# A change to a kernel

A Trainium2 kernel in raw Bass for eight cores. Each change is traced through the code before it is run; then its result is given, and at the end why.

## The inputs

The reference program's inputs, by name, type and shape, before any split over the cores:

~~~text
x: float32 [16, 128, 1024]
ctx_4096: float32 [16, 128, 1024]
L0_xattn_Wq: float32 [1024, 1024]
L0_xattn_bq: float32 [1024]
L0_xattn_Wk: float32 [1024, 256]
L0_xattn_bk: float32 [256]
L0_xattn_Wv: float32 [1024, 256]
L0_xattn_bv: float32 [256]
L0_xattn_Wo: float32 [1024, 1024]
L0_xattn_bo: float32 [1024]
L0_ffn_kernel: bool [1024, 1024]
L0_ffn_scale: float32 []
~~~

## The kernel

This version passes the check below.

~~~python
import concourse.bass as bass
from concourse import mybir
F32 = mybir.dt.float32
F32R = mybir.dt.float32r
F16 = mybir.dt.float16
ALU = mybir.AluOpType
ACT = mybir.ActivationFunctionType
AX = mybir.AxisListType.X
N_CORES = 8
N_BATCH = 16
NB = N_BATCH // N_CORES
P = 128
D = 1024
KC = D // P
TOK = NB * P
HD = 32
NKV = 8
G = 4
U4 = P // HD
J = NKV // U4
KV = NKV * HD
HI, LO = 0, 1
TERMS = ((HI, HI), (HI, LO), (LO, HI))
EPS = 1e-5
SOFTMAX_SCALE = float(HD) ** -0.5
P_EXC = 0.8
N_EXC = round(D * P_EXC)
INHIBIT = -4.0
FFN_UP = 256.0
HALF = D // 2
KVX = TOK + 2 * KV
RAW = 6
PR = 4
N_COLS = J * G + J + KV + 1
KB = 1024
WQ_PAIRS = KC // 2
KVX_CUT = TOK + KV
C_BK, C_BV, C_SCALE = J * G, J * G + J, J * G + J + KV
WQ0_AFTER = (6, 7, 7, 7)
def raw_order():
    order = []
    for k in range(KC):
        order += [("kvx", k, 0, KVX_CUT), ("kvx", k, KVX_CUT, KVX)] if k == 0 else [("kvx", k, 0, KVX)]
        order += [("wq", 0, pair) for pair in range(WQ_PAIRS) if WQ0_AFTER[pair] == k]
    order += [("wq", 1, pair) for pair in range(WQ_PAIRS)] + [("wo", k) for k in range(KC)]
    return order
RAW_CHUNKS = raw_order()
C_WQ1 = RAW_CHUNKS.index(("wq", 1, 0))
C_WO = RAW_CHUNKS.index(("wo", 0))
GROUPS = tuple((b, j) for j in range(J) for b in range(NB))
UNITS = tuple((b, j, u) for b, j in GROUPS for u in range(U4))
N_UNIT = len(UNITS)
FFN_COLS = (((0, HALF), (HALF, D)), ((0, HALF), (HALF, D - P), (D - P, D)))
FFN_FIRST = (0, len(FFN_COLS[0]))
N_WARM = 17
SP_STEPS = (
    ("load_x", 0), ("load_raw", 0), ("load_raw", 1), ("load_raw", 2), ("load_raw", 3), ("load_x", 1),
    ("load_raw", 4), ("load_raw", 5), ("load_raw", 6), ("load_raw", 7), ("load_raw", 9), ("load_raw", 8),
    ("load_cols",), ("load_raw", 10), ("load_raw", 11), ("load_raw", 12), ("load_raw", 13), ("load_raw", 14),
    ("load_raw", 15), ("load_raw", 16), ("load_raw", 17), ("load_raw", 18), ("load_raw", 19), ("load_raw", 20),
    ("turn_v",), ("load_raw", 21), ("load_bo",), ("load_raw", 22), ("load_raw", 23), ("load_raw", 24),
    ("store", 0, 0), ("store", 0, 1), ("store", 1, 0), ("store", 1, 1), ("store", 1, 2),)
POOL_STEPS = (
    ("inv_std", 0), ("split_lo", 3, 0, 1), ("inv_std", 1), ("scale_consts",), ("split_lo", 8, 0, 2),
    ("split_lo", 12, 1, 2), ("split_lo", 13, 0, 2), ("split_lo", 14, 1, 2), ("split_lo", 16, 1, 2),
    ("split_lo", 16, 0, 2), ("split_lo", 17, 1, 2), ("normalise", 0), ("normalise", 1), ("normalise", 2),
    ("normalise", 3), ("split_lo", 17, 0, 2), ("split_lo", 19, 0, 2), ("normalise", 4), ("normalise", 5),
    ("normalise", 6), ("normalise", 7), ("split_lo", 18, 0, 2), ("split_lo", 19, 1, 2), ("normalise", 8),
    ("normalise", 9), ("normalise", 10), ("normalise", 11), ("load_ffn",), ("normalise", 12), ("normalise", 13),
    ("normalise", 14), ("normalise", 15), ("add_bo", 0), ("add_bo", 1), ("inv_std", 2), ("inv_std", 3),)
ACT_STEPS = (
    ("split_hi", 0), ("split_hi", 1), ("split_hi", 2), ("split_hi", 3), ("xt_out", 0), ("split_hi", 4),
    ("split_hi", 5), ("split_hi", 6), ("split_hi", 7), ("split_hi", 9), ("split_hi", 8), ("xt_out", 1),
    ("k_out", 0), ("split_hi", 10), ("split_hi", 11), ("k_out", 1), ("split_hi", 12), ("split_hi", 13),
    ("split_hi", 14), ("q_out", 0, 0), ("split_hi", 15), ("q_out", 0, 1), ("q_out", 0, 2), ("split_hi", 16),
    ("q_out", 0, 3), ("split_hi", 17), ("exps", 0), ("exps", 1), ("exps", 2), ("q_out", 1, 0), ("exps", 3),
    ("q_out", 1, 1), ("split_hi", 19), ("split_hi", 18), ("exps", 4), ("exps", 5), ("exps", 6), ("exps", 7),
    ("y_out", 0), ("q_out", 1, 2), ("q_out", 1, 3), ("split_hi", 20), ("exps", 8), ("exps", 9), ("exps", 10),
    ("exps", 11), ("y_out", 1), ("split_hi", 21), ("split_hi", 23), ("exps", 12), ("exps", 13), ("y_out", 2),
    ("split_hi", 22), ("exps", 14), ("split_hi", 24), ("exps", 15), ("y_out", 3), ("x2t_out", 0),
    ("x2t_out", 1),)
DVE_STEPS = (
    ("x_stats", 0), ("x_norm", 0), ("split_lo", 0, 0, 1), ("split_lo", 1, 0, 1), ("split_lo", 2, 0, 1),
    ("x_stats", 1), ("split_lo", 4, 0, 1), ("split_lo", 5, 0, 1), ("x_norm", 1), ("split_lo", 6, 0, 1),
    ("xt_out", 0), ("split_lo", 7, 0, 1), ("split_lo", 9, 0, 1), ("xt_out", 1), ("split_lo", 8, 1, 2),
    ("split_lo", 10, 0, 1), ("split_lo", 11, 1, 2), ("split_lo", 11, 0, 2), ("v_out", 0),
    ("split_lo", 12, 0, 2), ("split_lo", 14, 0, 2), ("split_lo", 15, 0, 2), ("split_lo", 13, 1, 2),
    ("v_out", 1), ("split_lo", 15, 1, 2), ("row_max", 0), ("row_max", 1), ("row_max", 2), ("recip", 0),
    ("row_max", 3), ("recip", 1), ("recip", 2), ("turn_p", 0), ("recip", 3), ("turn_p", 1), ("turn_p", 2),
    ("row_max", 4), ("row_max", 5), ("turn_p", 3), ("recip", 4), ("row_max", 6), ("row_max", 7), ("recip", 5),
    ("split_lo", 18, 1, 2), ("recip", 6), ("turn_p", 4), ("turn_p", 5), ("recip", 7), ("turn_p", 6),
    ("y_out", 0), ("turn_p", 7), ("row_max", 8), ("row_max", 9), ("split_lo", 20, 0, 2), ("recip", 8),
    ("row_max", 10), ("row_max", 11), ("recip", 9), ("split_lo", 20, 1, 2), ("recip", 10), ("turn_p", 8),
    ("turn_p", 9), ("recip", 11), ("y_out", 1), ("turn_p", 10), ("turn_p", 11), ("row_max", 12),
    ("split_lo", 21, 1, 2), ("row_max", 13), ("split_lo", 23, 0, 2), ("recip", 12), ("row_max", 14),
    ("recip", 13), ("split_lo", 21, 0, 2), ("y_out", 2), ("row_max", 15), ("split_lo", 22, 1, 2),
    ("split_lo", 22, 0, 2), ("split_lo", 24, 0, 2), ("recip", 14), ("turn_p", 12), ("recip", 15),
    ("split_lo", 23, 1, 2), ("turn_p", 13), ("turn_p", 14), ("turn_p", 15), ("split_lo", 24, 1, 2),
    ("x2_out", 0, 0), ("y_out", 3), ("x2_out", 0, 1), ("x2_stats", 0), ("x2_norm", 0), ("x2t_out", 0),
    ("x2_out", 1, 0), ("x2_out", 1, 1), ("x2_stats", 1), ("ffn_out", 0, 0), ("x2_norm", 1), ("x2t_out", 1),
    ("ffn_out", 0, 1), ("ffn_out", 1, 0), ("ffn_out", 1, 1), ("ffn_out", 1, 2),)
PE_STEPS = (
    ("transpose_x", 0), ("kv_chunk", 0), ("kv_chunk", 1), ("kv_chunk", 2), ("kv_chunk", 3), ("kv_chunk", 4),
    ("kv_chunk", 5), ("transpose_x", 1), ("kv_chunk", 6), ("kv_chunk", 7), ("q_steps", 0, 2, 0, 1),
    ("q_steps", 0, 1, 0, 1), ("q_steps", 0, 3, 0, 2), ("q_steps", 0, 2, 1, 2), ("q_steps", 0, 1, 1, 3),
    ("q_steps", 0, 3, 2, 3), ("q_steps", 0, 2, 2, 3), ("q_steps", 0, 0, 0, 2), ("q_steps", 0, 3, 3, 4),
    ("q_steps", 0, 0, 2, 5), ("q_steps", 0, 2, 3, 4), ("q_steps", 0, 1, 3, 5), ("q_steps", 0, 2, 4, 5),
    ("q_steps", 0, 0, 5, 7), ("q_steps", 0, 1, 5, 6), ("q_steps", 0, 0, 7, 8), ("q_steps", 0, 1, 6, 7),
    ("q_steps", 0, 2, 5, 6), ("q_steps", 0, 1, 7, 8), ("q_steps", 0, 2, 6, 8), ("q_steps", 0, 3, 4, 8),
    ("scores", 0), ("q_steps", 1, 0, 0, 2), ("q_steps", 1, 1, 0, 2), ("q_steps", 1, 0, 2, 4),
    ("q_steps", 1, 1, 2, 3), ("q_steps", 1, 0, 4, 7), ("q_steps", 1, 1, 3, 5), ("q_steps", 1, 0, 7, 8),
    ("q_steps", 1, 1, 5, 8), ("q_steps", 1, 2, 0, 2), ("scores", 1), ("q_steps", 1, 2, 2, 5),
    ("q_steps", 1, 3, 0, 1), ("q_steps", 1, 2, 5, 6), ("q_steps", 1, 3, 1, 3), ("attend", 0),
    ("q_steps", 1, 2, 6, 7), ("q_steps", 1, 3, 3, 4), ("q_steps", 1, 2, 7, 8), ("q_steps", 1, 3, 4, 8),
    ("scores", 2), ("project", 0, 0, 0, 1), ("attend", 1), ("project", 0, 1, 0, 1), ("project", 0, 0, 1, 2),
    ("project", 0, 1, 1, 2), ("project", 0, 0, 2, 3), ("project", 0, 1, 2, 3), ("scores", 3),
    ("project", 0, 1, 3, 4), ("project", 0, 0, 3, 4), ("attend", 2), ("project", 1, 0, 0, 3),
    ("project", 1, 1, 0, 1), ("project", 0, 1, 4, 5), ("project", 1, 1, 1, 2), ("project", 1, 0, 3, 4),
    ("project", 0, 0, 4, 7), ("project", 0, 1, 5, 6), ("project", 0, 0, 7, 8), ("project", 0, 1, 6, 7),
    ("project", 1, 1, 2, 3), ("attend", 3), ("project", 1, 1, 3, 4), ("project", 0, 1, 7, 8),
    ("project", 1, 1, 4, 5), ("project", 1, 0, 4, 5), ("project", 1, 1, 5, 7), ("project", 1, 0, 5, 7),
    ("transpose_x2", 0), ("project", 1, 0, 7, 8), ("project", 1, 1, 7, 8), ("ffn", 0, 0, 13),
    ("transpose_x2", 1), ("ffn", 0, 13, 16), ("ffn", 1, 0, 24),)
def nth(table, *step):
    at = table.index(step)
    return sum(other[0] == step[0] for other in table[:at + 1])
def wait(engine, semaphore, count):
    if count > 0:
        engine.wait_ge(semaphore, count)
def attention_ffn(nc, kvx, x, wq, cols, wo, bo, ffn_w, out):
    base = (nc.sbuf_base + 31) // 32 * 32
    R_KVX = base
    R_WQ0 = R_KVX + KC * 2 * KVX * 4
    R_WQ1 = R_WQ0 + 32 * KB
    R_XT = R_WQ1 + 32 * KB
    R_QY = R_XT + 16 * KB
    R_X = R_QY + 16 * KB
    R_PT = R_X + 8 * KB
    R_X2 = R_PT + 8 * KB
    R_RAW = R_X2 + 8 * KB
    R_END = R_RAW + RAW * 4 * KB
    def at(name, shape, dtype, offset):
        return nc.alloc_sbuf_tensor_at(name, shape, dtype, offset=offset)
    cursor = [R_END]
    def const(name, shape, dtype):
        size = 4
        for s in shape[1:]:
            size *= s
        t = at(name, shape, dtype, cursor[0])
        cursor[0] += (size + 31) // 32 * 32
        return t
    kvx_s = at("kvx_s", [P, KC, 2, KVX], F32R, R_KVX)
    wq_s = [at(f"wq_s{j}", [P, WQ_PAIRS, 2, 2, G * P], F32R, r) for j, r in enumerate((R_WQ0, R_WQ1))]
    xt = at("xt", [P, KC, 2, TOK], F32R, R_XT)
    qy = at("qy", [P, J, G, 2, TOK], F32R, R_QY)
    q_s = at("q_s", [P, J, G, 2, TOK], F32, R_QY)
    x_norm_s = [at(f"x_norm{b}", [P, D], F32, R_X + b * 4 * KB) for b in range(NB)]
    pr = [at(f"pr{i}", [P, G, P], F32, R_X + i * 2 * KB) for i in range(PR)]
    pt = [at(f"pt{i}", [P, U4, G, P], F32, r) for i, r in enumerate((R_PT, R_KVX + 40 * KB))]
    raw = [at(f"raw{i}", [P, D], F32, R_RAW + i * 4 * KB) for i in range(RAW)]
    kvx_raw = [at(f"kvx_raw{k}", [P, KVX], F32, R_WQ1 + k * KVX * 4) for k in range(KC)]
    WO_A = 5
    wo_a = at("wo_a", [P, WO_A, 2, D], F32R, R_KVX)
    wo_b = at("wo_b", [P, KC - WO_A, 2, D], F32R, R_WQ0)
    ffn_s = at("ffn_s", [P, KC, D], F16, R_WQ1 + 16 * KB)
    x2 = [at(f"x2_{b}", [P, D], F32, R_X2 + b * 4 * KB) for b in range(NB)]
    xn2 = [at(f"xn2_{b}", [P, D], F32, R_WQ1 + (8 + b * 4) * KB) for b in range(NB)]
    bo_s = at("bo_s", [P, D], F32, R_WQ0 + 24 * KB)
    xnt = [at(f"xnt{b}", [P, 2, KC, P], F16, R_XT + b * 4 * KB) for b in range(NB)]
    v_s = const("v_s", [P, NB, KV], F32)
    v_turned = const("v_turned", [P, U4 - 1, NB, KV], F32)
    k_s = const("k_s", [P, J, TOK], F32)
    ident = const("ident", [P, P], F32)
    cols_s = const("cols_s", [P, N_COLS], F32)
    scale_d = const("scale_d", [P, 1], F32)
    minus_half = const("minus_half", [P, 1], F32)
    st = const("st", [P, 2, 6], F32)
    mv = [const(f"mv{i}", [P, 2], F32) for i in range(2)]
    ve = [const(f"ve{i}", [P, 1], F32) for i in range(2)]
    rstd = [const(f"rstd{i}", [P, 1], F32) for i in range(2)]
    bq_d = const("bq_d", [P, J * G], F32)
    rstd_inh = [const(f"rstd_inh{i}", [P, 1], F32) for i in range(2)]
    nb = [const(f"nb{i}", [P, G], F32) for i in range(U4)]
    sums = [const(f"sums{i}", [P, G], F32) for i in range(2)]
    rsum = [const(f"rsum{i}", [P, G], F32) for i in range(2)]
    assert cursor[0] <= nc.sbuf_usable_end, (cursor[0], nc.sbuf_usable_end)
    y_banks = nc.alloc_psum_tensor("bank6", [P, 2, HALF], F32)
    bank = [nc.alloc_psum_tensor(f"bank{i}", [P, HALF], F32)[:, :] for i in range(6)] + [
        y_banks[:, i, :] for i in range(2)]
    k_bank, v_bank, x_t = bank[0:2], bank[2:4], bank[6:8]
    q_bank = [bank[4:8], [bank[4], bank[5], bank[4], bank[5]]]
    score = bank[0:U4]
    o_bank = [[bank[4], bank[5]], [bank[0], bank[1]]]
    x2t_bank = [[bank[2], bank[3]], [bank[6], bank[7]]]
    ffn_bank = [[bank[4], bank[5]], [bank[2], bank[3], bank[0]]]
    def sem(name):
        return nc.alloc_semaphore(name)
    kvx_loaded = [sem(f"kvx_loaded{i}") for i in range(KC + 1)]
    raw_loaded = [sem(f"raw_loaded{i}") for i in range(RAW)]
    x_loaded = [sem(f"x_loaded{b}") for b in range(NB)]
    out_stored = [sem(f"out_stored{b}") for b in range(NB)]
    const_loaded, bo_loaded, ffn_loaded = sem("const_loaded"), sem("bo_loaded"), sem("ffn_loaded")
    const_made = sem("const_made")
    raw_hi, raw_lo_dve, raw_lo_pool = sem("raw_hi"), sem("raw_lo_dve"), sem("raw_lo_pool")
    kv_done, k_ready, v_ready = sem("kv_done"), sem("k_ready"), sem("v_ready")
    ln_stat, ln_var, ln_ve, ln_rstd, ln_inh = (
        sem("ln_stat"), sem("ln_var"), sem("ln_ve"), sem("ln_rstd"), sem("ln_inh"))
    xn_ready, xt_done, xt_hi, xt_ready = sem("xn_ready"), sem("xt_done"), sem("xt_hi"), sem("xt_ready")
    q_done, q_ready = sem("q_done"), sem("q_ready")
    qk_done, neg_max_ready = sem("qk_done"), sem("neg_max_ready")
    exp_done, rsum_ready, prob_ready = sem("exp_done"), sem("rsum_ready"), sem("prob_ready")
    v_moved, pt_ready, pv_half, pv_done = sem("v_moved"), sem("pt_ready"), sem("pv_half"), sem("pv_done")
    y_hi, y_ready = sem("y_hi"), sem("y_ready")
    xbo_ready, o_done, x2_ready = sem("xbo_ready"), sem("o_done"), sem("x2_ready")
    xn2_ready, x2t_done, x2t_hi, x2t_ready = (
        sem("xn2_ready"), sem("x2t_done"), sem("x2t_hi"), sem("x2t_ready"))
    ffn_done, out_ready = sem("ffn_done"), sem("out_ready")
    N_CONST_MADE = 5
    def raw_part(i, part):
        chunk = RAW_CHUNKS[i]
        if chunk[0] == "kvx":
            _, k, c0, c1 = chunk
            return kvx_s[:, k, part, c0:c1], kvx_raw[k][:, c0:c1]
        slot = raw[slot_use(i) % RAW]
        if chunk[0] == "wq":
            _, j, pair = chunk
            return wq_s[j][:, pair, part, :, :].rearrange("p k c -> p (k c)"), slot[:, :]
        return wo_part(chunk[1], part), slot[:, :]
    def slot_use(i):
        return sum(c[0] != "kvx" for c in RAW_CHUNKS[:i])
    def kvx_count(i):
        return sum(c[0] == "kvx" for c in RAW_CHUNKS[:i])
    def slot_chunk(u):
        return [i for i, c in enumerate(RAW_CHUNKS) if c[0] != "kvx"][u]
    def wo_part(k, part):
        return wo_a[:, k, part, :] if k < WO_A else wo_b[:, k - WO_A, part, :]
    def lo_count(table, i, part):
        pieces = [step for step in table if step[0] == "split_lo"]
        return max((n + 1 for n, (_, chunk, h, halves) in enumerate(pieces)
                    if chunk == i and (part is None or halves == 1 or h == part)), default=0)
    def wait_split(engine, *chunks, part=None):
        wait(engine, raw_lo_pool, max(lo_count(POOL_STEPS, i, part) for i in chunks))
        wait(engine, raw_lo_dve, max(lo_count(DVE_STEPS, i, part) for i in chunks))
    def q_count(j, g):
        return j * G + g + 1
    block = nc.Block()
    with block:
        @block.sync
        def _(sp):
            def load_x(b):
                sp.dma_start(x2[b][:, :], x[b * P:(b + 1) * P, :]).then_inc(x_loaded[b], 16)
            def load_cols():
                sp.dma_start(cols_s[:, :], cols).then_inc(const_loaded, 16)
            def load_raw(i):
                if RAW_CHUNKS[i][0] == "kvx":
                    _, k, c0, c1 = RAW_CHUNKS[i]
                    sp.dma_start(kvx_raw[k][:, c0:c1], kvx[k, :, c0:c1]).then_inc(kvx_loaded[kvx_count(i)], 16)
                else:
                    u = slot_use(i)
                    if u >= RAW:
                        wait_split(sp, slot_chunk(u - RAW))
                    src = wq[RAW_CHUNKS[i][1], RAW_CHUNKS[i][2]] if i < C_WO else wo[RAW_CHUNKS[i][1]]
                    sp.dma_start(raw[u % RAW][:, :], src).then_inc(raw_loaded[u % RAW], 16)
            def turn_v():
                sp.wait_ge(v_ready, NB)
                for t in range(1, U4):
                    cut = P - t * HD
                    sp.dma_start(v_turned[0:cut, t - 1, :, :], v_s[P - cut:P, :, :]).then_inc(v_moved, 16)
                    sp.dma_start(v_turned[cut:P, t - 1, :, :], v_s[0:P - cut, :, :]).then_inc(v_moved, 16)
            def load_bo():
                sp.wait_ge(q_done, G)
                sp.dma_start(bo_s[:, :], bo.partition_broadcast(P)).then_inc(bo_loaded, 16)
            def store(b, i):
                c0, c1 = FFN_COLS[b][i]
                sp.wait_ge(out_ready, FFN_FIRST[b] + i + 1)
                sp.dma_start(out[b * P:(b + 1) * P, c0:c1], x2[b][:, c0:c1]).then_inc(out_stored[b], 16)
            for step, *i in SP_STEPS:
                if step == "load_x":
                    load_x(*i)
                elif step == "load_cols":
                    load_cols()
                elif step == "load_raw":
                    load_raw(*i)
                elif step == "turn_v":
                    turn_v()
                elif step == "load_bo":
                    load_bo()
                elif step == "store":
                    store(*i)
            for b in range(NB):
                sp.wait_ge(out_stored[b], len(FFN_COLS[b]) * 16)
        @block.gpsimd
        def _(pool):
            pool.memset(ident[:, :], 0.0).then_inc(const_made, 1)
            pool.memset(minus_half[:, :], -0.5).then_inc(const_made, 1)
            pool.wait_ge(const_made, 2)
            pool.affine_select(out=ident[:, :], in_=ident[:, :], compare_op=ALU.not_equal, fill=1.0,
                               base=0, pattern=[[-1, P]], channel_multiplier=1).then_inc(const_made, 1)
            def inv_std(i):
                pool.wait_ge(ln_ve, i + 1)
                pool.tensor_tensor(rstd[i % NB][:, :], ve[i % NB][:, :], minus_half[:, :],
                                   ALU.pow).then_inc(ln_rstd, 1)
            def split_lo(i, h, halves):
                lo, whole = raw_part(i, LO)
                hi, _ = raw_part(i, HI)
                width = whole.shape[1] // halves
                cols = slice(h * width, (h + 1) * width)
                pool.wait_ge(raw_hi, nth(ACT_STEPS, "split_hi", i))
                pool.tensor_tensor(lo[:, cols], whole[:, cols], hi[:, cols].bitcast(F32),
                                   ALU.subtract).then_inc(raw_lo_pool, 1)
            def scale_consts():
                pool.wait_ge(const_loaded, 16)
                pool.tensor_scalar(scale_d[:, :], cols_s[:, C_SCALE:C_SCALE + 1], 1.0 / FFN_UP, None,
                                   ALU.mult).then_inc(const_made, 1)
                pool.tensor_scalar(bq_d[:, :], cols_s[:, 0:J * G], SOFTMAX_SCALE, None,
                                   ALU.mult).then_inc(const_made, 1)
            def normalise(n):
                pool.wait_ge(rsum_ready, n + 1)
                pool.tensor_tensor(pr[n % PR][:, :, :], pr[n % PR][:, :, :],
                                   rsum[n % 2][:, :].unsqueeze(2).broadcast_to([P, G, P]),
                                   ALU.mult).then_inc(prob_ready, 1)
            def add_bo(b):
                pool.wait_ge(bo_loaded, 16)
                pool.wait_ge(xn_ready, b + 1)
                pool.tensor_tensor(x2[b][:, :], x2[b][:, :], bo_s[:, :], ALU.add).then_inc(xbo_ready, 1)
            def load_ffn():
                pool.wait_ge(q_done, J * G)
                pool.dma_start(ffn_s[:, :, :], ffn_w.rearrange("(k p) n -> p k n", p=P)).then_inc(ffn_loaded, 16)
            for step, *i in POOL_STEPS:
                if step == "split_lo":
                    split_lo(*i)
                elif step == "inv_std":
                    inv_std(*i)
                elif step == "scale_consts":
                    scale_consts()
                elif step == "normalise":
                    normalise(*i)
                elif step == "load_ffn":
                    load_ffn()
                elif step == "add_bo":
                    add_bo(*i)
        @block.scalar
        def _(act):
            def split_hi(i):
                if RAW_CHUNKS[i][0] == "kvx":
                    act.wait_ge(kvx_loaded[kvx_count(i)], 16)
                else:
                    u = slot_use(i)
                    act.wait_ge(raw_loaded[u % RAW], 16 * (u // RAW + 1))
                if i == C_WQ1:
                    wait_split(act, *[c for c in range(C_WQ1) if RAW_CHUNKS[c][0] == "kvx"])
                if i == C_WO:
                    act.wait_ge(kv_done, J + NB)
                if i == C_WO + WO_A:
                    act.wait_ge(q_done, G)
                hi, whole = raw_part(i, HI)
                act.activation(hi, whole, ACT.Copy).then_inc(raw_hi, 1)
            def xt_out(b):
                for r in range(2):
                    act.wait_ge(xt_done, 2 * b + r + 1)
                    act.activation(xt[:, 4 * r:4 * r + 4, HI, b * P:(b + 1) * P],
                                   x_t[r][:, :].rearrange("p (k t) -> p k t", k=4), ACT.Copy).then_inc(xt_hi, 1)
            def k_out(j):
                act.wait_ge(kv_done, j + 1)
                act.wait_ge(const_loaded, 16)
                act.activation(k_s[:, j, :], k_bank[j][:, 0:TOK], ACT.Identity,
                               bias=cols_s[:, C_BK + j:C_BK + j + 1]).then_inc(k_ready, 1)
            def q_out(j, g):
                act.wait_ge(q_done, q_count(j, g))
                act.wait_ge(const_made, N_CONST_MADE)
                m = j * G + g
                act.activation(q_s[:, j, g, HI, :], q_bank[j][g][:, 0:TOK], ACT.Identity,
                               bias=bq_d[:, m:m + 1]).then_inc(q_ready, 1)
            def exps(n):
                act.wait_ge(neg_max_ready, n + 1)
                wait(act, pt_ready, n - PR + 1)
                wait(act, rsum_ready, n - 1)
                for g in range(G):
                    last = act.activation(pr[n % PR][:, g, :], score[n % U4][:, g * P:(g + 1) * P], ACT.Exp,
                                          bias=nb[n % U4][:, g:g + 1],
                                          accum_out=sums[n % 2][:, g:g + 1])
                last.then_inc(exp_done, 1)
            def y_out(grp):
                b, j = GROUPS[grp]
                act.wait_ge(pv_done, grp + 1)
                act.activation(qy[:, j, :, HI, b * P:(b + 1) * P].rearrange("p g (i q) -> p i g q", i=2),
                               y_banks[:, :, 0:2 * P].rearrange("p i (g q) -> p i g q", g=G),
                               ACT.Copy).then_inc(y_hi, 1)
            def x2t_out(b):
                for r in range(2):
                    act.wait_ge(x2t_done, 2 * b + r + 1)
                    act.activation(xnt[b][:, HI, 4 * r:4 * r + 4, :],
                                   x2t_bank[b][r][:, :].rearrange("p (k t) -> p k t", k=4), ACT.Copy,
                                   scale=FFN_UP).then_inc(x2t_hi, 1)
            for step, *i in ACT_STEPS:
                if step == "split_hi":
                    split_hi(*i)
                elif step == "xt_out":
                    xt_out(*i)
                elif step == "k_out":
                    k_out(*i)
                elif step == "q_out":
                    q_out(*i)
                elif step == "exps":
                    exps(*i)
                elif step == "y_out":
                    y_out(*i)
                elif step == "x2t_out":
                    x2t_out(*i)
        @block.vector
        def _(dve):
            def split_lo(i, h, halves):
                lo, whole = raw_part(i, LO)
                hi, _ = raw_part(i, HI)
                width = whole.shape[1] // halves
                cols = slice(h * width, (h + 1) * width)
                dve.wait_ge(raw_hi, nth(ACT_STEPS, "split_hi", i))
                dve.tensor_tensor(lo[:, cols], whole[:, cols], hi[:, cols].bitcast(F32),
                                  ALU.subtract).then_inc(raw_lo_dve, 1)
            def ln_stats(i, src, h):
                if h == 0:
                    wait(dve, ln_var, i)
                dve.bn_stats(st[:, h, :], src[:, h * HALF:(h + 1) * HALF]).then_inc(ln_stat, 1)
            def ln_aggregate(i):
                b = i % NB
                dve.wait_ge(ln_stat, 2 * i + 2)
                dve.bn_aggr(mv[b][:, :], st[:, :, :].rearrange("p a b -> p (a b)")).then_inc(ln_var, 1)
                dve.wait_ge(ln_var, i + 1)
                dve.tensor_scalar(ve[b][:, :], mv[b][:, 1:2], EPS, float(HD) if i < NB else 1.0,
                                  ALU.add, ALU.mult).then_inc(ln_ve, 1)
            def x_stats(b):
                dve.wait_ge(x_loaded[b], 16)
                for h in range(2):
                    ln_stats(b, x2[b], h)
                ln_aggregate(b)
            def x_norm(b):
                dve.wait_ge(ln_rstd, b + 1)
                dve.tensor_scalar(x_norm_s[b][:, :], x2[b][:, :], mv[b][:, 0:1], rstd[b][:, 0:1],
                                  ALU.subtract, ALU.mult).then_inc(xn_ready, 1)
            def xt_out(b):
                for r in range(2):
                    dve.wait_ge(xt_hi, 2 * b + r + 1)
                    dst = xt[:, 4 * r:4 * r + 4, :, b * P:(b + 1) * P]
                    dve.tensor_tensor(dst[:, :, LO, :], x_t[r][:, :].rearrange("p (k t) -> p k t", k=4),
                                      dst[:, :, HI, :].bitcast(F32), ALU.subtract).then_inc(xt_ready, 1)
            def v_out(b):
                dve.wait_ge(const_loaded, 16)
                dve.wait_ge(kv_done, J + b + 1)
                dve.tensor_tensor(v_s[:, b, :], v_bank[b][:, 0:KV], cols_s[:, C_BV:C_BV + KV],
                                  ALU.add).then_inc(v_ready, 1)
            def row_max(n):
                dve.wait_ge(qk_done, n // U4 + 1)
                dve.tensor_reduce(nb[n % U4][:, :], score[n % U4][:, :].rearrange("p (g k) -> p g k", g=G),
                                  AX, ALU.max, negate=True).then_inc(neg_max_ready, 1)
            def recip(n):
                dve.wait_ge(exp_done, n + 1)
                wait(dve, prob_ready, n - 1)
                dve.reciprocal(rsum[n % 2][:, :], sums[n % 2][:, :]).then_inc(rsum_ready, 1)
            def turn_p(n):
                dve.wait_ge(prob_ready, n + 1)
                wait(dve, pv_done, n // U4 - 1)
                dve.transpose(pt[n // U4 % 2][:, n % U4, :, :], pr[n % PR][:, :, :]).then_inc(pt_ready, 1)
            def y_out(grp):
                b, j = GROUPS[grp]
                dve.wait_ge(y_hi, grp + 1)
                hi, lo = (qy[:, j, :, part, b * P:(b + 1) * P].rearrange("p g (i q) -> p i g q", i=2)
                          for part in (HI, LO))
                dve.tensor_tensor(lo, y_banks[:, :, 0:2 * P].rearrange("p i (g q) -> p i g q", g=G),
                                  hi.bitcast(F32), ALU.subtract).then_inc(y_ready, 1)
            def x2_out(b, h):
                dve.wait_ge(o_done, 2 * b + h + 1)
                dve.wait_ge(xbo_ready, b + 1)
                cols = slice(h * HALF, (h + 1) * HALF)
                dve.tensor_tensor(x2[b][:, cols], o_bank[b][h][:, :], x2[b][:, cols],
                                  ALU.add).then_inc(x2_ready, 1)
                dve.wait_ge(x2_ready, 2 * b + h + 1)
                ln_stats(NB + b, x2[b], h)
            def x2_stats(b):
                ln_aggregate(NB + b)
            def x2_norm(b):
                dve.wait_ge(ln_rstd, NB + b + 1)
                dve.tensor_scalar(rstd_inh[b][:, :], rstd[b][:, :], INHIBIT, None, ALU.mult).then_inc(ln_inh, 1)
                dve.tensor_scalar(xn2[b][:, 0:N_EXC], x2[b][:, 0:N_EXC], mv[b][:, 0:1], rstd[b][:, 0:1],
                                  ALU.subtract, ALU.mult)
                dve.wait_ge(ln_inh, b + 1)
                dve.tensor_scalar(xn2[b][:, N_EXC:D], x2[b][:, N_EXC:D], mv[b][:, 0:1], rstd_inh[b][:, 0:1],
                                  ALU.subtract, ALU.mult).then_inc(xn2_ready, 1)
            def x2t_out(b):
                for r in range(2):
                    dve.wait_ge(x2t_hi, 2 * b + r + 1)
                    dve.scalar_tensor_tensor(
                        out=xnt[b][:, LO, 4 * r:4 * r + 4, :],
                        in0=x2t_bank[b][r][:, :].rearrange("p (k t) -> p k t", k=4), scalar=FFN_UP,
                        in1=xnt[b][:, HI, 4 * r:4 * r + 4, :],
                        op0=ALU.mult, op1=ALU.subtract).then_inc(x2t_ready, 1)
            def ffn_out(b, i):
                dve.wait_ge(ffn_done, FFN_FIRST[b] + i + 1)
                c0, c1 = FFN_COLS[b][i]
                cols = slice(c0, c1)
                dve.scalar_tensor_tensor(out=x2[b][:, cols], in0=ffn_bank[b][i][:, 0:c1 - c0], scalar=scale_d[:, 0:1],
                                         in1=x2[b][:, cols], op0=ALU.mult, op1=ALU.add).then_inc(out_ready, 1)
            for step, *i in DVE_STEPS:
                if step == "split_lo":
                    split_lo(*i)
                elif step == "x_stats":
                    x_stats(*i)
                elif step == "x_norm":
                    x_norm(*i)
                elif step == "xt_out":
                    xt_out(*i)
                elif step == "v_out":
                    v_out(*i)
                elif step == "row_max":
                    row_max(*i)
                elif step == "recip":
                    recip(*i)
                elif step == "turn_p":
                    turn_p(*i)
                elif step == "y_out":
                    y_out(*i)
                elif step == "x2_out":
                    x2_out(*i)
                elif step == "x2_stats":
                    x2_stats(*i)
                elif step == "x2_norm":
                    x2_norm(*i)
                elif step == "x2t_out":
                    x2t_out(*i)
                elif step == "ffn_out":
                    ffn_out(*i)
        @block.tensor
        def _(pe):
            def kv_chunk(k):
                keys = RAW_CHUNKS.index(("kvx", k, 0, KVX if k else KVX_CUT))
                values = keys if k else RAW_CHUNKS.index(("kvx", k, KVX_CUT, KVX))
                def k_product(j, w_part, c_part):
                    return pe.matmul(k_bank[j][:, 0:TOK], kvx_s[:, k, w_part, TOK + j * P:TOK + (j + 1) * P],
                                     kvx_s[:, k, c_part, 0:TOK],
                                     start=k == 0 and (w_part, c_part) == TERMS[0],
                                     stop=k == KC - 1 and (w_part, c_part) == TERMS[-1])
                def v_product(b, c_part, w_part):
                    return pe.matmul(v_bank[b][:, 0:KV], kvx_s[:, k, c_part, b * P:(b + 1) * P],
                                     kvx_s[:, k, w_part, TOK + KV:TOK + 2 * KV],
                                     start=k == 0 and (c_part, w_part) == TERMS[0],
                                     stop=k == KC - 1 and (c_part, w_part) == TERMS[-1])
                pe.wait_ge(raw_hi, nth(ACT_STEPS, "split_hi", keys))
                for j in range(J):
                    k_product(j, *TERMS[0])
                if k:
                    for b in range(NB):
                        v_product(b, *TERMS[0])
                wait_split(pe, keys)
                for j in range(J):
                    for term in TERMS[1:]:
                        last = k_product(j, *term)
                    if k == KC - 1:
                        last.then_inc(kv_done, 1)
                if not k:
                    pe.wait_ge(raw_hi, nth(ACT_STEPS, "split_hi", values))
                    for b in range(NB):
                        v_product(b, *TERMS[0])
                    wait_split(pe, values)
                for b in range(NB):
                    for term in TERMS[1:]:
                        last = v_product(b, *term)
                    if k == KC - 1:
                        last.then_inc(kv_done, 1)
            def transpose_x(b):
                pe.wait_ge(xn_ready, b + 1)
                for r in range(2):
                    wait(pe, xt_ready, 2 * (b - 1) + r + 1)
                    for k in range(4):
                        c = 4 * r + k
                        last = pe.transpose(x_t[r][:, k * P:(k + 1) * P], x_norm_s[b][:, c * P:(c + 1) * P],
                                            ident[:, :])
                    last.then_inc(xt_done, 1)
            def q_steps(j, g, k0, k1):
                for k in range(k0, k1):
                    if k == 0 and j == 1:
                        pe.wait_ge(q_ready, q_count(0, g) if g < 2 else q_count(1, g - 2))
                    chunk = RAW_CHUNKS.index(("wq", j, k // 2))
                    xt_half = 2 * NB - 1 + k // 4
                    pe.wait_ge(raw_hi, nth(ACT_STEPS, "split_hi", chunk))
                    for w_part, x_part in TERMS:
                        if j == 0 and k == 0 and g >= 2 and (w_part, x_part) == TERMS[0]:
                            pe.wait_ge(xt_ready, 2 * NB - 1 + g - 2)
                        if j == 0 and k % 4 == 0 and w_part == HI:
                            pe.wait_ge(xt_hi if x_part == HI else xt_ready, xt_half)
                        if w_part == LO:
                            wait_split(pe, chunk, part=k % 2)
                        last = pe.matmul(q_bank[j][g][:, 0:TOK],
                                         wq_s[j][:, k // 2, w_part, k % 2, g * P:(g + 1) * P], xt[:, k, x_part, :],
                                         start=k == 0 and (w_part, x_part) == TERMS[0],
                                         stop=k == KC - 1 and (w_part, x_part) == TERMS[-1])
                    if k == KC - 1:
                        last.then_inc(q_done, 1)
            def scores(grp):
                b, j = GROUPS[grp]
                for g in range(G):
                    pe.wait_ge(q_ready, q_count(j, g))
                    for u in range(U4):
                        rows = slice(u * HD, (u + 1) * HD)
                        if g == 0 and grp == 0:
                            pe.wait_ge(*((k_ready, u + 1) if u < J else (v_ready, u - J + 1)))
                        elif g == 0:
                            pe.wait_ge(exp_done, U4 * (grp - 1) + u + 1)
                        last = pe.matmul(score[u][:, g * P:(g + 1) * P],
                                         q_s[rows, j, g, HI, b * P:(b + 1) * P],
                                         k_s[rows, j, b * P:(b + 1) * P], start=True, stop=True)
                last.then_inc(qk_done, 1)
            def attend(grp):
                b, j = GROUPS[grp]
                pe.wait_ge(pt_ready, U4 * (grp + 1))
                if grp == 0:
                    pe.wait_ge(q_ready, q_count(0, G - 1))
                    pe.wait_ge(v_moved, 16 * 2 * (U4 - 1))
                wait(pe, y_ready, grp)
                for r in range(2):
                    if r == 1:
                        pe.wait_ge(pv_half, grp + 1)
                    for t in range(U4):
                        for h in range(2):
                            i = 2 * h + r
                            rows = slice(i * HD, (i + 1) * HD)
                            keys = (i + t) % U4 * HD
                            for u in range(U4):
                                cols = slice((j * U4 + u) * HD, (j * U4 + u + 1) * HD)
                                v_rows = v_s[rows, b, cols] if t == 0 else v_turned[rows, t - 1, b, cols]
                                y_tile = y_banks[u * HD:(u + 1) * HD, h, 0:2 * P].rearrange("p (g q) -> p g q", g=G)
                                last = pe.matmul(y_tile[:, :, r * HD:(r + 1) * HD], v_rows,
                                                 pt[grp % 2][rows, u, :, keys:keys + HD],
                                                 start=t == 0, stop=t == U4 - 1)
                    last.then_inc(pv_half if r == 0 else pv_done, 1)
            def project(b, h, k0, k1):
                for k in range(k0, k1):
                    j, g = divmod(k, G)
                    if k == 0:
                        if b == 0:
                            pe.wait_ge(q_ready, q_count(1, 2 + h))
                        else:
                            pe.wait_ge(exp_done, N_UNIT - U4 + h + 1)
                    if g == 0:
                        pe.wait_ge(y_hi, GROUPS.index((b, j)) + 1)
                    pe.wait_ge(raw_hi, nth(ACT_STEPS, "split_hi", C_WO + k))
                    for y_part, w_part in TERMS:
                        if w_part == LO:
                            wait_split(pe, C_WO + k, part=h)
                        if g == 0 and y_part == LO:
                            pe.wait_ge(y_ready, GROUPS.index((b, j)) + 1)
                        last = pe.matmul(o_bank[b][h][:, :], qy[:, j, g, y_part, b * P:(b + 1) * P],
                                         wo_part(k, w_part)[:, h * HALF:(h + 1) * HALF],
                                         start=k == 0 and (y_part, w_part) == TERMS[0],
                                         stop=k == KC - 1 and (y_part, w_part) == TERMS[-1])
                    if k == KC - 1:
                        last.then_inc(o_done, 1)
            def transpose_x2(b):
                pe.wait_ge(xn2_ready, b + 1)
                if b == 0:
                    pe.wait_ge(exp_done, N_UNIT)
                else:
                    pe.wait_ge(y_ready, len(GROUPS))
                for r in range(2):
                    for k in range(4):
                        c = 4 * r + k
                        last = pe.transpose(x2t_bank[b][r][:, k * P:(k + 1) * P],
                                            xn2[b][:, c * P:(c + 1) * P], ident[:, :])
                    last.then_inc(x2t_done, 1)
            def ffn(b, s0, s1):
                for s in range(s0, s1):
                    i, k = divmod(s, KC)
                    c0, c1 = FFN_COLS[b][i]
                    if s == 0:
                        pe.wait_ge(ffn_loaded, 16)
                    if k == 0 and b == 0:
                        pe.wait_ge(x2_ready, i + 1)
                    if k == 0 and (b, i) == (1, 2):
                        pe.wait_ge(x2_ready, 2 * b + 1)
                    if s in (0, 4):
                        pe.wait_ge(x2t_ready, 2 * b + s // 4 + 1)
                    for part in (HI, LO):
                        last = pe.matmul(ffn_bank[b][i][:, 0:c1 - c0], xnt[b][:, part, k, :], ffn_s[:, k, c0:c1],
                                         start=k == 0 and part == HI, stop=k == KC - 1 and part == LO)
                    if k == KC - 1:
                        last.then_inc(ffn_done, 1)
            def warm(n):
                for _ in range(n):
                    pe.transpose(x_t[1][:, 0:P], ident[:, :], ident[:, :])
            pe.wait_ge(const_made, 3)
            warm(N_WARM)
            for step, *i in PE_STEPS:
                if step == "warm":
                    warm(*i)
                elif step == "kv_chunk":
                    kv_chunk(*i)
                elif step == "transpose_x":
                    transpose_x(*i)
                elif step == "q_steps":
                    q_steps(*i)
                elif step == "scores":
                    scores(*i)
                elif step == "attend":
                    attend(*i)
                elif step == "project":
                    project(*i)
                elif step == "transpose_x2":
                    transpose_x2(*i)
                elif step == "ffn":
                    ffn(*i)
def kernel(x, ctx_4096, L0_xattn_Wq, L0_xattn_bq, L0_xattn_Wk, L0_xattn_bk, L0_xattn_Wv, L0_xattn_bv,
           L0_xattn_Wo, L0_xattn_bo, L0_ffn_kernel, L0_ffn_scale):
    import numpy as np
    import concourse.bacc as bacc
    from concourse.bass_utils import run_bass_kernel_spmd
    wq = np.asarray(L0_xattn_Wq).reshape(WQ_PAIRS, 2, P, J, U4, G, HD).transpose(3, 0, 2, 1, 5, 4, 6)
    wo = np.asarray(L0_xattn_Wo).reshape(J, U4, G, HD, D).transpose(0, 2, 1, 3, 4)
    bq = np.asarray(L0_xattn_bq).reshape(J, U4, G, HD).transpose(1, 3, 0, 2).reshape(P, J * G)
    bk = np.asarray(L0_xattn_bk).reshape(J, P).T
    wk = np.asarray(L0_xattn_Wk).reshape(KC, P, KV)
    wv = np.asarray(L0_xattn_Wv).reshape(KC, P, KV)
    shared = {
        "wq": wq.reshape(J, WQ_PAIRS, P, D),
        "cols": np.concatenate([bq, bk, np.broadcast_to(np.asarray(L0_xattn_bv), (P, KV)),
                                np.broadcast_to(np.asarray(L0_ffn_scale), (P, 1))], axis=1),
        "wo": wo.reshape(KC, P, D),
        "bo": np.asarray(L0_xattn_bo),
        "ffn_w": np.asarray(L0_ffn_kernel),
    }
    shared = {n: np.ascontiguousarray(a) for n, a in shared.items()}
    x_cores = np.asarray(x).reshape(N_CORES, TOK, D)
    ctx_cores = np.asarray(ctx_4096).reshape(N_CORES, TOK, D)
    in_maps = []
    for core in range(N_CORES):
        ctx_t = ctx_cores[core].T.reshape(KC, P, TOK)
        in_maps.append({"kvx": np.ascontiguousarray(np.concatenate([ctx_t, wk, wv], axis=2)),
                        "x": np.ascontiguousarray(x_cores[core]), **shared})
    nc = bacc.Bacc("TRN2", target_bir_lowering=False, num_devices=1)
    args = [nc.dram_tensor(n, a.shape, mybir.dt.from_np(a.dtype), kind="ExternalInput").ap()
            for n, a in in_maps[0].items()]
    out = nc.dram_tensor("out", (TOK, D), F32, kind="ExternalOutput").ap()
    attention_ffn(nc, *args, out)
    r = run_bass_kernel_spmd(nc, in_maps, core_ids=list(range(N_CORES)))
    return np.concatenate([np.asarray(r.results[c]["out"]) for c in range(N_CORES)]).reshape(N_BATCH, P, D)
~~~

## The check

Each version is built for the chip and then run in the instruction-level simulator with its race detector on. The run must end, and the outputs must be finite and agree with the reference within bounds. A version can fail by a data race, a semaphore race, a deadlock, NaN or inf, wrong values, a read of memory that it has not written, or a refusal by the build. The simulator fills memory that was never written with NaN and refuses most reads of bytes that still belong to an earlier tile.

## Change 1, to the kernel above

~~~diff
--- before.py
+++ after.py
@@ -85,20 +85,21 @@
     ("xt_out", 0), ("split_lo", 7, 0, 1), ("split_lo", 9, 0, 1), ("xt_out", 1), ("split_lo", 8, 1, 2),
     ("split_lo", 10, 0, 1), ("split_lo", 11, 1, 2), ("split_lo", 11, 0, 2), ("v_out", 0),
     ("split_lo", 12, 0, 2), ("split_lo", 14, 0, 2), ("split_lo", 15, 0, 2), ("split_lo", 13, 1, 2),
-    ("v_out", 1), ("split_lo", 15, 1, 2), ("row_max", 0), ("row_max", 1), ("row_max", 2), ("recip", 0),
-    ("row_max", 3), ("recip", 1), ("recip", 2), ("turn_p", 0), ("recip", 3), ("turn_p", 1), ("turn_p", 2),
-    ("row_max", 4), ("row_max", 5), ("turn_p", 3), ("recip", 4), ("row_max", 6), ("row_max", 7), ("recip", 5),
+    ("v_out", 1), ("split_lo", 15, 1, 2), ("q_out", 0, 0), ("q_out", 0, 1), ("q_out", 0, 2), ("q_out", 0, 3),
+    ("row_max", 0), ("row_max", 1), ("row_max", 2), ("recip", 0), ("row_max", 3), ("q_out", 1, 0), ("recip", 1),
+    ("recip", 2), ("turn_p", 0), ("recip", 3), ("turn_p", 1), ("turn_p", 2), ("q_out", 1, 1), ("row_max", 4),
+    ("row_max", 5), ("turn_p", 3), ("recip", 4), ("row_max", 6), ("row_max", 7), ("recip", 5),
     ("split_lo", 18, 1, 2), ("recip", 6), ("turn_p", 4), ("turn_p", 5), ("recip", 7), ("turn_p", 6),
-    ("y_out", 0), ("turn_p", 7), ("row_max", 8), ("row_max", 9), ("split_lo", 20, 0, 2), ("recip", 8),
-    ("row_max", 10), ("row_max", 11), ("recip", 9), ("split_lo", 20, 1, 2), ("recip", 10), ("turn_p", 8),
-    ("turn_p", 9), ("recip", 11), ("y_out", 1), ("turn_p", 10), ("turn_p", 11), ("row_max", 12),
-    ("split_lo", 21, 1, 2), ("row_max", 13), ("split_lo", 23, 0, 2), ("recip", 12), ("row_max", 14),
-    ("recip", 13), ("split_lo", 21, 0, 2), ("y_out", 2), ("row_max", 15), ("split_lo", 22, 1, 2),
-    ("split_lo", 22, 0, 2), ("split_lo", 24, 0, 2), ("recip", 14), ("turn_p", 12), ("recip", 15),
-    ("split_lo", 23, 1, 2), ("turn_p", 13), ("turn_p", 14), ("turn_p", 15), ("split_lo", 24, 1, 2),
-    ("x2_out", 0, 0), ("y_out", 3), ("x2_out", 0, 1), ("x2_stats", 0), ("x2_norm", 0), ("x2t_out", 0),
-    ("x2_out", 1, 0), ("x2_out", 1, 1), ("x2_stats", 1), ("ffn_out", 0, 0), ("x2_norm", 1), ("x2t_out", 1),
-    ("ffn_out", 0, 1), ("ffn_out", 1, 0), ("ffn_out", 1, 1), ("ffn_out", 1, 2),)
+    ("y_out", 0), ("turn_p", 7), ("q_out", 1, 2), ("q_out", 1, 3), ("row_max", 8), ("row_max", 9),
+    ("split_lo", 20, 0, 2), ("recip", 8), ("row_max", 10), ("row_max", 11), ("recip", 9),
+    ("split_lo", 20, 1, 2), ("recip", 10), ("turn_p", 8), ("turn_p", 9), ("recip", 11), ("y_out", 1),
+    ("turn_p", 10), ("turn_p", 11), ("row_max", 12), ("split_lo", 21, 1, 2), ("row_max", 13),
+    ("split_lo", 23, 0, 2), ("recip", 12), ("row_max", 14), ("recip", 13), ("split_lo", 21, 0, 2), ("y_out", 2),
+    ("row_max", 15), ("split_lo", 22, 1, 2), ("split_lo", 22, 0, 2), ("split_lo", 24, 0, 2), ("recip", 14),
+    ("turn_p", 12), ("recip", 15), ("split_lo", 23, 1, 2), ("turn_p", 13), ("turn_p", 14), ("turn_p", 15),
+    ("split_lo", 24, 1, 2), ("x2_out", 0, 0), ("y_out", 3), ("x2_out", 0, 1), ("x2_stats", 0), ("x2_norm", 0),
+    ("x2t_out", 0), ("x2_out", 1, 0), ("x2_out", 1, 1), ("x2_stats", 1), ("ffn_out", 0, 0), ("x2_norm", 1),
+    ("x2t_out", 1), ("ffn_out", 0, 1), ("ffn_out", 1, 0), ("ffn_out", 1, 1), ("ffn_out", 1, 2),)
 PE_STEPS = (
     ("transpose_x", 0), ("kv_chunk", 0), ("kv_chunk", 1), ("kv_chunk", 2), ("kv_chunk", 3), ("kv_chunk", 4),
     ("kv_chunk", 5), ("transpose_x", 1), ("kv_chunk", 6), ("kv_chunk", 7), ("q_steps", 0, 2, 0, 1),
@@ -206,7 +207,7 @@
     ln_stat, ln_var, ln_ve, ln_rstd, ln_inh = (
         sem("ln_stat"), sem("ln_var"), sem("ln_ve"), sem("ln_rstd"), sem("ln_inh"))
     xn_ready, xt_done, xt_hi, xt_ready = sem("xn_ready"), sem("xt_done"), sem("xt_hi"), sem("xt_ready")
-    q_done, q_ready = sem("q_done"), sem("q_ready")
+    q_done, q_half, q_ready = sem("q_done"), sem("q_half"), sem("q_ready")
     qk_done, neg_max_ready = sem("qk_done"), sem("neg_max_ready")
     exp_done, rsum_ready, prob_ready = sem("exp_done"), sem("rsum_ready"), sem("prob_ready")
     v_moved, pt_ready, pv_half, pv_done = sem("v_moved"), sem("pt_ready"), sem("pv_half"), sem("pv_done")
@@ -369,8 +370,8 @@
                 act.wait_ge(q_done, q_count(j, g))
                 act.wait_ge(const_made, N_CONST_MADE)
                 m = j * G + g
-                act.activation(q_s[:, j, g, HI, :], q_bank[j][g][:, 0:TOK], ACT.Identity,
-                               bias=bq_d[:, m:m + 1]).then_inc(q_ready, 1)
+                act.activation(q_s[:, j, g, HI, :], q_bank[j][g][:, TOK:2 * TOK], ACT.Identity,
+                               bias=bq_d[:, m:m + 1]).then_inc(q_half, 1)
             def exps(n):
                 act.wait_ge(neg_max_ready, n + 1)
                 wait(act, pt_ready, n - PR + 1)
@@ -448,6 +449,10 @@
                 dve.wait_ge(kv_done, J + b + 1)
                 dve.tensor_tensor(v_s[:, b, :], v_bank[b][:, 0:KV], cols_s[:, C_BV:C_BV + KV],
                                   ALU.add).then_inc(v_ready, 1)
+            def q_out(j, g):
+                dve.wait_ge(q_half, q_count(j, g))
+                dve.tensor_tensor(q_s[:, j, g, HI, :], q_bank[j][g][:, 0:TOK], q_s[:, j, g, HI, :],
+                                  ALU.add).then_inc(q_ready, 1)
             def row_max(n):
                 dve.wait_ge(qk_done, n // U4 + 1)
                 dve.tensor_reduce(nb[n % U4][:, :], score[n % U4][:, :].rearrange("p (g k) -> p g k", g=G),
@@ -510,6 +515,8 @@
                     xt_out(*i)
                 elif step == "v_out":
                     v_out(*i)
+                elif step == "q_out":
+                    q_out(*i)
                 elif step == "row_max":
                     row_max(*i)
                 elif step == "recip":
@@ -581,17 +588,20 @@
                     chunk = RAW_CHUNKS.index(("wq", j, k // 2))
                     xt_half = 2 * NB - 1 + k // 4
                     pe.wait_ge(raw_hi, nth(ACT_STEPS, "split_hi", chunk))
-                    for w_part, x_part in TERMS:
-                        if j == 0 and k == 0 and g >= 2 and (w_part, x_part) == TERMS[0]:
-                            pe.wait_ge(xt_ready, 2 * NB - 1 + g - 2)
-                        if j == 0 and k % 4 == 0 and w_part == HI:
-                            pe.wait_ge(xt_hi if x_part == HI else xt_ready, xt_half)
-                        if w_part == LO:
-                            wait_split(pe, chunk, part=k % 2)
-                        last = pe.matmul(q_bank[j][g][:, 0:TOK],
-                                         wq_s[j][:, k // 2, w_part, k % 2, g * P:(g + 1) * P], xt[:, k, x_part, :],
-                                         start=k == 0 and (w_part, x_part) == TERMS[0],
-                                         stop=k == KC - 1 and (w_part, x_part) == TERMS[-1])
+                    if j == 0 and k == 0 and g >= 2:
+                        pe.wait_ge(xt_ready, 2 * NB - 1 + g - 2)
+                    if j == 0 and k % 4 == 0:
+                        pe.wait_ge(xt_ready, xt_half)
+                    w = wq_s[j][:, k // 2, :, k % 2, g * P:(g + 1) * P]
+                    def whole():
+                        return pe.matmul(q_bank[j][g][:, :], w[:, HI, :], xt[:, k, :, :].rearrange("p a t -> p (a t)"),
+                                         start=k == 0, stop=k == KC - 1)
+                    if k < KC - 1:
+                        whole()
+                    wait_split(pe, chunk, part=k % 2)
+                    last = pe.matmul(q_bank[j][g][:, 0:TOK], w[:, LO, :], xt[:, k, HI, :], start=False, stop=False)
+                    if k == KC - 1:
+                        last = whole()
                     if k == KC - 1:
                         last.then_inc(q_done, 1)
             def scores(grp):
@@ -684,7 +694,7 @@
                         last.then_inc(ffn_done, 1)
             def warm(n):
                 for _ in range(n):
-                    pe.transpose(x_t[1][:, 0:P], ident[:, :], ident[:, :])
+                    pe.transpose(q_bank[0][1][:, 0:P], ident[:, :], ident[:, :])
             pe.wait_ge(const_made, 3)
             warm(N_WARM)
             for step, *i in PE_STEPS:
~~~

### Trace

1. The hunks in order.
- `DVE_STEPS`: eight `q_out` entries are added. j=0 comes before `("row_max", 0)`, (1,0) after row_max 3, (1,1) after turn_p 2, and (1,2),(1,3) after turn_p 7. The rest keeps its order.
- Semaphores: `q_half` is new.
- ACT `q_out`: reads `q_bank[j][g][:, TOK:2 * TOK]`, writes `q_s`, and increments `q_half` instead of `q_ready`.
- DVE `q_out`: new. It waits on `q_half`, adds columns 0:TOK to `q_s` in place and increments `q_ready`. A dispatch branch is added.
- PE `q_steps`: two matmuls per k instead of three; one has 512 columns.
- `warm`: target moves from bank 7 (`x_t[1]`) to `q_bank[0][1]`, bank 5.

2. Shapes of the new matmul. TOK = 256, so `xt[:, k, :, :]` is [128, 2, 256], contiguous, and `"p a t -> p (a t)"` gives 512 columns. The output `q_bank[j][g][:, :]` is 512 fp32 = 2 KiB, exactly one bank. The Trainium skill puts the limit at 512 moving columns and one bank per matmul, and `project` already streams 512 F32R columns. `w` is [128, 2, 128], and `w[:, HI, :]` is the old stationary slice. Legal.

3. Algebra. Columns 0:256 collect w_hi·x_hi plus w_lo·x_hi; columns 256:512 collect w_hi·x_lo. ACT writes columns 256:512 plus bias, and DVE adds columns 0:256. The sum is the same three `TERMS` plus the bias, added once.

4. Accumulation flags. k=0: `whole()` with start=True clears the bank's bits and writes all 512 columns, then the LO product with start=False adds on 0:256. k=3: whole adds on 512, LO adds on 256. k=7: `if k < KC - 1` skips the first call, LO adds, then `last = whole()` closes with stop=True over all 512. Could the LO product meet cleared bits? Only another start in that bank would clear them. Banks 4 to 7 hold one group each for j=0. For j=1, g=2 shares bank 4 with g=0 but starts only after the `q_ready` wait in step 7. `last` at k=7 is the final matmul, so `q_done` covers everything; matmuls complete in program order per the Trainium skill.

5. Waits removed on `xt`. The old code waited on `xt_hi` for HI and `xt_ready` for LO. Now `pe.wait_ge(xt_ready, xt_half)` stands alone. xt_half is 3 for k=0 and 4 for k=4. `xt_ready` counts b0r0, b0r1, b1r0, b1r1, so 3 means chunks 0–3 of both batches and 4 means all. Does that cover the HI halves? DVE's `xt_out` does `dve.wait_ge(xt_hi, 2 * b + r + 1)` before each increment, so ACT's write is covered transitively. Banks 6 and 7 (g=2,3) keep the wait `2 * NB - 1 + g - 2` = 3 and 4, after DVE's last read of each. The raw_hi wait remains, and `wait_split` still precedes the LO weight.

6. `q_half` and `q_ready` counts. PE finishes (0,0),(0,1),(0,2),(0,3),(1,0),(1,1),(1,2),(1,3): its entries ending at 8 appear in that order. ACT's and DVE's entries have the same order. Each semaphore has one incrementing engine, so count n names exactly one tile. DVE's in-place read of `q_s` follows ACT's write through `dve.wait_ge(q_half, q_count(j, g))`. The operand pair is one PSUM and one SBUF input, fp32 out to SBUF: allowed.

7. Bank reuse. ACT and DVE read the same bank, ordered by `q_half`. PE's q(1,0) writes bank 4 after `q_ready` ≥ 1, now from DVE, hence after both readers. q(1,2) waits for 5, q(1,3) for 6. `attend(0)` on banks 6,7 waits for 4. `project(0,h)` waits for 7 and 8. Every later writer stands behind the second reader.

8. `q_s`/`qy` overlap. ACT `y_out(0)` writes `qy[:, 0, :, HI, 0:128]` over the bytes DVE `q_out` wrote. Ordered? `q_ready` → `scores` → exps → attend → `pv_done` → `y_out`. For j=1, `y_out(2)` follows attend 2, after scores(2), which waits for 5 to 8. The chain holds.

9. Deadlock, j=0 part. DVE's q_out(0,0..3) needs ACT through q_out(0,3), with split_hi 15 and 16 between. Their loads wait for the lo splits of chunks 8 and 10, earlier on DVE and Pool. DVE's split_lo 15 comes before q_out(0,0) and needs split_hi 15, behind ACT q_out(0,0), which needs only `q_done` 1. That needs chunks 8, 10, 11, 12, whose DVE lo splits are earlier and whose Pool pieces are free. PE reaches q(0,3) end before scores(0). No cycle.

10. j=1 part.
- DVE q_out(1,0) needs ACT q_out(1,0), behind exps 0–2. These need neg_max 3 and rsum 1: row_max 0–2 and recip 0, all earlier on DVE. `q_done` 5 needs PE q(1,0), interleaved with q(1,1), whose k=0 wait is `q_ready` 2: met.
- recip 1 comes after it; ACT's exps 3 needs rsum 2, also after ACT q_out(1,0). Consistent.
- q_out(1,1): ACT needs exps 3; PE q(1,1,5,8) precedes q(1,2,0,2), so the latter's wait for 5 does not block it. Earlier turn_p 2 needs normalise 2, which needs recip 2.
- row_max 4 needs scores(1), after q(1,2,0,2) with `q_ready` 5: met earlier.
- q(1,3,0,1) waits for 6 before attend(0); q_out(1,1) is ahead of turn_p 3, which attend(0) needs. Fine.
- q_out(1,2),(1,3): ACT places them after exps 7 and y_out 0; DVE after turn_p 7. PE runs q(1,2) and q(1,3) after attend(0) with no further wait on DVE. scores(2) then gets 5 to 8, and row_max 8 follows.

11. `warm` in bank 5. Columns 0:128 are written by PE only; the next writer is q(0,1) at k=0 with start=True over the bank, same engine. No reader intervenes, so no stale value survives.

12. Other readers of `q_done` (`load_bo`, `load_ffn`, split_hi 22) guard the reuse of weights; `q_done` still marks the last matmul reading them.

13. Forecast: no fault found. The riskiest access is PE restarting bank 4 or 5 after two readers, closed by `pe.wait_ge(q_ready, ...)` with `q_ready` now issued by DVE after `q_half`. The remaining doubt is how the simulator treats a 256-column add inside a 512-column group; the written bits make it sound. A pass is expected.

Verdict before the run: it passes the check (chance of passing: 91 in 100).

### Result

The version passed the check.

## Why change 1 passed

A near version deadlocked:

~~~text
DeadlockException: Deadlock detected!
simulate(): machine quiescent with 23 timeline(s) still parked — deadlock:
  core 0 I-1152: parked on SemWait { wait: SyncWait { sync_type: semaphore, id: 140, ant_name: Some("q_ready"), wait_mode: sem_ge_imm, wait_value: Some(5), wait_reg: None }, receive_overhead_ns: 12 }
  core 0 I-163: parked on SemWait { wait: SyncWait { sync_type: semaphore, id: 125, ant_name: Some("raw_lo_pool"), wait_mode: sem_ge_imm, wait_value: Some(9), wait_reg: None }, receive_overhead_ns: 0 }
[cut]
~~~

From that version to this one:

~~~diff
--- before.py
+++ after.py
@@ -87,7 +87,7 @@
     ("split_lo", 12, 0, 2), ("split_lo", 14, 0, 2), ("split_lo", 15, 0, 2), ("split_lo", 13, 1, 2),
     ("v_out", 1), ("split_lo", 15, 1, 2), ("q_out", 0, 0), ("q_out", 0, 1), ("q_out", 0, 2), ("q_out", 0, 3),
-    ("row_max", 0), ("row_max", 1), ("q_out", 1, 0), ("q_out", 1, 1), ("row_max", 2), ("recip", 0),
-    ("row_max", 3), ("recip", 1), ("recip", 2), ("turn_p", 0), ("recip", 3), ("turn_p", 1), ("turn_p", 2),
-    ("row_max", 4), ("row_max", 5), ("turn_p", 3), ("recip", 4), ("row_max", 6), ("row_max", 7), ("recip", 5),
+    ("row_max", 0), ("row_max", 1), ("row_max", 2), ("recip", 0), ("row_max", 3), ("q_out", 1, 0), ("recip", 1),
+    ("recip", 2), ("turn_p", 0), ("recip", 3), ("turn_p", 1), ("turn_p", 2), ("q_out", 1, 1), ("row_max", 4),
+    ("row_max", 5), ("turn_p", 3), ("recip", 4), ("row_max", 6), ("row_max", 7), ("recip", 5),
     ("split_lo", 18, 1, 2), ("recip", 6), ("turn_p", 4), ("turn_p", 5), ("recip", 7), ("turn_p", 6),
     ("y_out", 0), ("turn_p", 7), ("q_out", 1, 2), ("q_out", 1, 3), ("row_max", 8), ("row_max", 9),
~~~

The place most easily broken is where DVE's new `("q_out", 1, 0)` stands against ACT's list. ACT runs `("exps", 0), ("exps", 1), ("exps", 2), ("q_out", 1, 0), ("exps", 3), ("q_out", 1, 1)`. `exps(2)` waits for `neg_max_ready` 3, which is `row_max` 2, and `rsum_ready` 1, which is `recip` 0. Here DVE has `("row_max", 2), ("recip", 0), ("row_max", 3), ("q_out", 1, 0)`, so both come first. `("q_out", 1, 1)` likewise follows `recip` 1, needed by `exps(3)`.

In the near version `("q_out", 1, 0)` stood before `("row_max", 2)`. DVE waited for `q_half` 5, which ACT gives only after `exps(2)`, while `exps(2)` waited for `row_max` 2 behind it on DVE: a cycle. The code decides it, since each engine takes its list in order.

The message shows two victims. I-1152, waiting for `q_ready` 5, is likely PE at `q_steps(1, 2, ...)`, k=0. I-163, waiting for `raw_lo_pool` 9, is likely SP at `load_raw(23)`, which needs slot chunk 17; that Pool piece follows `("normalise", 3)`, which needs `recip` 3. The cycle's own two waits are in the cut part or unlisted.

The trace in hindsight. The forecast was right. Step 10 decided it: it sets `exps` 0–2 against `neg_max` 3 and `rsum` 1 before `q_out(1,0)`, exactly what the near version violates.

A false statement stands in step 10: "PE runs q(1,2) and q(1,3) after attend(0)". `PE_STEPS` runs k 0 to 5 of q(1,2) and k 0 to 2 of q(1,3) before `("attend", 0)`; only the remainder follows. The conclusion survives, as the early starts need `q_ready` 5 and 6, and both DVE steps precede `turn_p` 3. Step 9 is also too narrow where it says that ACT `q_out(0,0)` "needs only `q_done` 1": it waits for `const_made` 5 too, which Pool's `scale_consts` gives without any of the new steps, so no cycle follows.

The doubt in step 13 about the 256-column add within a 512-column group is settled for the simulator only; on a chip it is not run.

To carry over. When an evacuation is split over two engines with fixed step lists, check for each new step that everything its partner engine does before the signal depends only on steps earlier in its own list.
